# A change to a kernel

A Trainium2 kernel in raw Bass. Each change is traced through the code before it is run; then its result is given, and at the end why.

## The inputs

The reference program's inputs, by name, type and shape:

~~~text
L0_attn_x: float32 [16, 256, 128]
L0_attn_W_el: float32 [128, 24]
L0_attn_b_el: float32 [24]
L0_attn_W_le: float32 [24, 128]
L0_attn_b_le: float32 [128]
L0_ffn_router_w: float32 [64, 128]
L0_ffn_e_bias: float32 [64]
L0_ffn_Wg: float32 [64, 128, 64]
L0_ffn_Wu: float32 [64, 128, 64]
L0_ffn_Wd: float32 [64, 64, 128]
L0_ffn_SWg: float32 [128, 128]
L0_ffn_SWu: float32 [128, 128]
L0_ffn_SWd: float32 [128, 128]
~~~

## The kernel

This version passes the check below. Parts that the changes do not touch are left out, as marked.

~~~python
from contextlib import ExitStack
import concourse.bass as bass
from concourse import mybir
ALU = mybir.AluOpType
ACT = mybir.ActivationFunctionType
AX = mybir.AxisListType
F32 = mybir.dt.float32
F32R = mybir.dt.float32r
BF16 = mybir.dt.bfloat16
I32 = mybir.dt.int32
P = 128
D = 128
CODE = 24
CHECK = 12
NE = 64
# ... lines 16 to 19 left out
PAIR = 2
# ... lines 21 to 57 left out
XW = X_COEF + NE
NS = 4
def recurrent_block_kernel(nc, x, const, sort_const, w_el, wle_pad, bel_col, router_t, e_bias, wgu, wd, shared, out):
    T = x.shape[0]
# ... lines 62 to 66 left out
    BLK = 512
# ... lines 68 to 70 left out
    SEG = 2 * BLK
    ST = SEG // P
# ... lines 73 to 77 left out
    rank_dram = nc.dram_tensor("coef_by_rank_sorted", [NE + PAIR + 32, T], F32).ap()
    moe_dram = nc.dram_tensor("moe_rows", [T, D], F32).ap()
    moe_rows = moe_dram.rearrange("(p j) e -> p (j e)", j=NT)
    with ExitStack() as ctx:
        def sb(name, shape, dt=F32):
            return ctx.enter_context(nc.sbuf_tensor(name, shape, dt))
        def sem(name):
            return ctx.enter_context(nc.semaphore(name))
# ... lines 86 to 127 left out
        sums = sb("sums", [1, 8])
        mean = sb("mean", [1, 8])
        cnt = sb("cnt", [1, 8])
        lns = sb("lns", [1, 8])
        dimc = sb("dimc", [P, 2])
        ang = sb("ang", [P, 16])
        cel = sb("cel", [P, CODE])
        hb_bf = sb("hb_bf", [P, P], BF16)
        wb_bf = sb("wb_bf", [P, P], BF16)
        s_t = sb("s_t", [P, T])
        (corr, wle_sb, wle_h, wle_l, cel_h, cel_l, dft_f, circ, circ_h, circ_l) = shared_place([
            ("corr", [P, 2 * BLK], F32R), ("wle_sb", [P, 4 * D], F32), ("wle_h", [P, 4 * D], F32R),
            ("wle_l", [P, 4 * D], F32R), ("cel_h", [P, 4, D], F32R), ("cel_l", [P, 4, D], F32R),
            ("dft_f", [P, D], F32), ("circ", [P, D], F32), ("circ_h", [P, D], F32R), ("circ_l", [P, D], F32R)])
        raw_gu = [sb(f"raw_gu{b}", [P, 2 * D]) for b in range(2)]
        raw_wd = [sb(f"raw_wd{b}", [P, D]) for b in range(2)]
        gu_h = [sb(f"gu_h{b}", [P, 2 * D], F32R) for b in range(2)]
        gu_l = [sb(f"gu_l{b}", [P, 2 * D], F32R) for b in range(2)]
        wd_h = [sb(f"wd_h{b}", [P, D], F32R) for b in range(2)]
        wd_l = [sb(f"wd_l{b}", [P, D], F32R) for b in range(2)]
        yb = sb("yb", [P, SEG])
        coef_s = [sb("coef_s", [P, BLK]), flat[:, 2 * ST * XW + SEG:2 * ST * XW + SEG + BLK]]
        spare = sb("spare", [P, 2 * P])
        rt_h = sb("rt_h", [P, NE], F32R)
        rt_l = sb("rt_l", [P, NE], F32R)
        score, hi4, lo4, wsel = shared_place([
            ("score", [P, NT, NE], F32), ("hi4", [P, RT * NG, 4], F32), ("lo4", [P, RT * NG, 4], F32),
            ("wsel", [P, RT, NE], F32)])
        y_a = sb("y_a", [P, T])
        sfc = sb("sfc", [P, NT, NE])
        hi2, lo2, lo2b, top1, sec1, sec2, gsx, gtop, gtaken, gmask, etop = shared_place([
            ("hi2", [P, RT * NG, 2], F32), ("lo2", [P, RT * NG, 2], F32), ("lo2b", [P, RT * NG, 2], F32),
            ("top1", [P, RT * NG], F32), ("sec1", [P, RT * NG], F32), ("sec2", [P, RT * NG], F32),
            ("gsx", [P, RT, TOPG + NG], F32), ("gtop", [P, RT, 8], F32), ("gtaken", [P, RT, TOPG + NG], F32),
            ("gmask", [P, RT * NG], F32), ("etop", [P, RT, 8], F32)])
        wa_h = [sb(f"wa_h{b}", [P, 3 * D], F32R) for b in range(3)]
        wa_l = [sb(f"wa_l{b}", [P, 3 * D], F32R) for b in range(3)]
        wsum = sb("wsum", [P, RT])
        winv = sb("winv", [P, RT])
        coef, bits, syn, sgn, pat = shared_place([
            ("coef", [P, NT, NE], F32), ("bits", [P, 2 * BLK], BF16), ("syn", [P, 2 * BLK], BF16),
            ("sgn", [P, 2 * BLK], BF16), ("pat", [P, 2 * BLK], BF16)])
        hh_all = sb("hh_all", [P, 4 * BLK], F32R)
        hl_all = sb("hl_all", [P, 4 * BLK], F32R)
        coef_t = sfc[:, :, :].rearrange("p (c t) e -> p c (t e)", c=NCH)
        cb_s = [sfc[:, b * CT * 2:(b + 1) * CT * 2, :].rearrange("p t e -> p (t e)") for b in range(2)]
        uses = sb("uses", [P, NCH])
        warm = sb("warm", [P, 1])
        u_int = sb("u_int", [P, 1], I32)
        ukey = sb("ukey", [P, 1])
        above = sb("above", [P, NE])
        rank = sb("rank", [P, 1])
        place = sb("place", [P, 2 * NE])
        order = sb("order", [1, 3 * NPAIR], I32)
        level = sb("level", [P, NT])
        level_at = sb("level_at", [P, NT])
        in_row = sb("in_row", [P, n_g])
        starts = sb("starts", [P, n_g])
        jump = sb("jump", [P, LV])
        behind = sb("behind", [P, NT])
        pos_f = sb("pos_f", [P, NT])
        pos = sb("pos", [P, NT], I32)
        over = sb("over", [1, NS * n_g])
        depth = sb("depth", [1, 8])
        depths = sb("depths", [1, 1], I32)
        ids = sb("ids", [P, NT], I32)
        zeros = sb("zeros", [P, NE])
        zero_w = sb("zero_w", [P, P], F32R)
        WP = 3 * D
        sw_h = sb("sw_h", [P, WP], F32R)
        sw_l = sb("sw_l", [P, WP], F32R)
        raw_a = [sb(f"raw_a{b}", [P, WP]) for b in range(2)]
        sraw = raw_a[1]
        cb_a = [sb(f"cb_a{b}", [P, SEG]) for b in range(3)]
        sg_all = sb("sg_all", [P, 2 * BLK])
        sgc_all = sb("sgc_all", [P, 2 * BLK])
        sg = [sg_all[:, b * BLK:(b + 1) * BLK] for b in range(2)]
        sgc = [sgc_all[:, b * BLK:(b + 1) * BLK] for b in range(2)]
        hh = [hh_all[:, b * BLK:(b + 1) * BLK] for b in range(4)]
        hl = [hl_all[:, b * BLK:(b + 1) * BLK] for b in range(4)]
# ... lines 208 to 213 stand in the diff
        cst_in = sem("cst_in")
        rt_in = sem("rt_in")
        small_in = sem("small_in")
        srt_in = sem("srt_in")
        dve_step = sem("dve_step")
        act_step = sem("act_step")
        pool_step = sem("pool_step")
        zero_ready = sem("zero_ready")
        ones_ready = sem("ones_ready")
        bel_ready = sem("bel_ready")
        var_ready = sem("var_ready")
        std_ready = sem("std_ready")
        rstd_ready = sem("rstd_ready")
        xn_dve_ready = sem("xn_dve_ready")
        xn_act_ready = sem("xn_act_ready")
        xt_ready = sem("xt_ready")
        xh_ready = sem("xh_ready")
        xfull_ready = sem("xfull_ready")
        xl_ready = sem("xl_ready")
        rt_h_ready = sem("rt_h_ready")
        rt_l_ready = sem("rt_l_ready")
        logit_ready = sem("logit_ready")
        score_ready = sem("score_ready")
        sfc_ready = sem("sfc_ready")
        mm_ready = sem("mm_ready")
        mm_turned = sem("mm_turned")
        den_ready = sem("den_ready")
        blk_ready = sem("blk_ready")
        sums_ready = sem("sums_ready")
        cnt_ready = sem("cnt_ready")
        ln_ready = sem("ln_ready")
        dim_ps_ready = sem("dim_ps_ready")
        dimc_ready = sem("dimc_ready")
        ang_ready = sem("ang_ready")
        sin_ready = sem("sin_ready")
        dftf_ready = sem("dftf_ready")
        circ_ps_ready = sem("circ_ps_ready")
        circ_ready = sem("circ_ready")
        circ_h_ready = sem("circ_h_ready")
        circ_l_ready = sem("circ_l_ready")
        cel_ps_ready = sem("cel_ps_ready")
        cel_ready = sem("cel_ready")
        cel_h_ready = sem("cel_h_ready")
        cel_l_ready = sem("cel_l_ready")
        hbwb_ready = sem("hbwb_ready")
        wle_h_ready = sem("wle_h_ready")
        wle_l_ready = sem("wle_l_ready")
        lat_ready = sem("lat_ready")
        bits_ready = sem("bits_ready")
        syn_ps_ready = sem("syn_ps_ready")
        syn_ready = sem("syn_ready")
        wt_ps_ready = sem("wt_ps_ready")
        pat_ready = sem("pat_ready")
        diff_ready = sem("diff_ready")
        corr_ready = sem("corr_ready")
        s_ps_ready = sem("s_ps_ready")
        s_ready = sem("s_ready")
        winv_ready = sem("winv_ready")
        coef_ready = [sem(f"coef_ready{r}") for r in range(2)]
        coeft_ps_ready = sem("coeft_ps_ready")
        coeft_ready = sem("coeft_ready")
        coeft_out = [sem(f"coeft_out{c}") for c in range(NCH)]
        used_ps_ready = sem("used_ps_ready")
        key_ready = sem("key_ready")
        row_ready = sem("row_ready")
        place_ready = sem("place_ready")
        order_ps_ready = sem("order_ps_ready")
        order_ready = sem("order_ready")
        sw_h_ready = sem("sw_h_ready")
        sw_l_ready = sem("sw_l_ready")
        by_rank_ps_ready = sem("by_rank_ps_ready")
        by_rank_ready = sem("by_rank_ready")
        reach_ready = sem("reach_ready")
        totals_ready = sem("totals_ready")
        pos_ready = sem("pos_ready")
        depth_ready = sem("depth_ready")
        rows_out = sem("rows_out")
        xr_in = [sem(f"xr_in{b}") for b in range(2)]
# ... lines 292 to 298 stand in the diff
        misc_full = sem("misc_full")
        raw_a_in = [sem(f"raw_a_in{b}") for b in range(2)]
        wa_h_ready = sem("wa_h_ready")
        wa_l_ready = sem("wa_l_ready")
        cb_a_in = [sem(f"cb_a_in{b}") for b in range(3)]
        raw_gu_in = [sem(f"raw_gu_in{b}") for b in range(2)]
        raw_wd_in = [sem(f"raw_wd_in{b}") for b in range(2)]
        gu_h_ready = sem("gu_h_ready")
        gu_l_ready = sem("gu_l_ready")
        wd_h_ready = sem("wd_h_ready")
        wd_l_ready = sem("wd_l_ready")
        cb_s_in = [sem(f"cb_s_in{b}") for b in range(2)]
        gu_ready = sem("gu_ready")
        silu_ready = sem("silu_ready")
        sgc_ready = sem("sgc_ready")
        h_ready = sem("h_ready")
        hh_ready = sem("hh_ready")
        hl_ready = sem("hl_ready")
        down_done = sem("down_done")
        y_free = sem("y_free")
        yr_ready = [sem(f"yr_ready{b}") for b in range(2)]
        yr_out = [sem(f"yr_out{b}") for b in range(2)]
        moe_in = [sem(f"moe_in{s}") for s in range(NS)]
        summed = sem("summed")
        sum_ready = sem("sum_ready")
        gate_ready = sem("gate_ready")
        gs_ready = sem("gs_ready")
        res_ready = sem("res_ready")
        res_out = [sem(f"res_out{i}") for i in range(4)]
        block = ctx.enter_context(nc.Block())
        listing = y_ps[:, 3, :]
        extremes_t = y_ps[0:1, 0, 0:2 * P].rearrange("p (i n) -> p i n", i=2)
        S_BANK = (2, 3, 0, 1, 0, 1, 2, 3)
        g_bank = gu_ps[:, 0, :]
        misc = gu_ps[:, 3, :]
        def y_bank(b):
            return gu_ps[:, 1 + b, :]
        def u_bank(q):
            return y_ps[:, q, :]
        END_BANKS = (misc, u_bank(0), u_bank(1), u_bank(2), u_bank(3), g_bank)
        def bank_of(what):
            return END_BANKS[AT_END.index(what) % len(END_BANKS)] if what in AT_END else misc
        RANK_BANK = (gu_ps[:, 1, :], gu_ps[:, 2, :], gu_ps[:, 3, :], y_ps[:, 2, :])
        def tile(buf, j):
            return buf[:, j * D:(j + 1) * D]
        def xn_tile(j):
            return xc[:, j, 0:D]
        def columns(s, b):
            return slice(s * SEG + b * BLK, s * SEG + (b + 1) * BLK)
        def block_columns(k):
            return slice(k * BLK, (k + 1) * BLK)
        first_units = [(s, b, p) for s in range(NS) for p in (None, *FIRST[s]) for b in range(2)]
        second_units = [(s, b, p) for s in range(NS) for p in SECOND[s] for b in range(2)]
        N1, N2 = len(first_units), len(second_units)
        begin_1 = [first_units.index((s, 0, None)) for s in range(NS)] + [N1]
        begin_2 = [second_units.index((s, 0, SECOND[s][0])) for s in range(NS)] + [N2]
        cb_uses = [(1, s, p) for s in range(NS) for p in FIRST[s]] + [(2, s, p) for s in range(NS) for p in SECOND[s]]
        cb_use = {what: a for a, what in enumerate(cb_uses)}
        n_uses_1 = sum(len(FIRST[s]) for s in range(NS))
        def weigher(n):
            if first_units[n][2] is None:
                return None
            return "pool" if n < 4 or n >= N1 - 4 else "dve"
        def weighed(n):
            return sum(weigher(i) == "pool" for i in range(n + 1))
        BEHIND = N1 - weighed(N1 - 1)
        LAST_DVE = 8
        SHARING = (2, 3)
        def not_pool(s, u):
            return BEHIND + 2 * sum(o < s for o in SHARING) + (min(u, 2) if s in SHARING else 0)
        TURN_AT = ({0: ("coef", 1), 1: ("x", 1, 0), 2: ("coef", 2), 3: ("x", 1, 1)},
                   {0: ("x", 2, 0), 1: ("coef", 3), 2: ("x", 2, 1), 3: ("y", 0, 0)},
                   {0: ("x", 3, 0), 1: ("y", 0, 1), 2: ("x", 3, 1), 3: ("y", 1, 0)},
                   {0: ("y", 1, 1), 3: ("y", 2, 0)},
                   {0: ("y", 2, 1), 2: ("y", 3, 0), 3: ("y", 3, 1)})
        turns = [("coef", 0), ("x", 0, 0), ("x", 0, 1)] + [what for at in TURN_AT for what in at.values()]
        AT_UNIT = {12: ("add", 0), 13: ("add", 1), 14: ("back", 0), 15: ("back", 1)}
        AT_END = [("add", 2), ("add", 3), ("add", 4), ("add", 5), ("back", 2), ("back", 3),
                ("add", 6), ("add", 7), ("back", 4), ("back", 5), ("back", 6), ("back", 7)]
        turns += list(AT_UNIT.values()) + AT_END
# ... lines 379 to 401 left out
        def _(sp):
# ... lines 403 to 405 left out
                if g == 5:
                    sp.dma_start(cst[:, :], const).then_inc(cst_in, 16)
                    sp.dma_start(rt_sb[:, :], router_t).then_inc(rt_in, 16)
            for dst, src in ((wel_sb, w_el), (wle_sb, wle_pad), (bel_sb, bel_col), (sraw, shared)):
                sp.dma_start(dst[:, :], src).then_inc(small_in, 16)
            sp.dma_start(eb_sb[:, :], e_bias.to_broadcast([P, NE])).then_inc(small_in, 16)
            sp.dma_start(srt[:, :], sort_const).then_inc(srt_in, 16)
            sp.wait_ge(zero_ready, 1)
            sp.dma_start(rank_dram[NE:NE + PAIR, :].rearrange("r (q n) -> (r q) n", n=NE), zeros[:, :])\
              .then_inc(zero_rows_out, 16)
            by_tile = coef_dram.rearrange("e (c t a p) -> e c t a p", c=NCH, a=2, p=P)
            for c in range(NCH):
                sp.wait_ge(coeft_ready, c + 1)
                for a in range(2):
                    sp.dma_start(by_tile[:, c, :, a, :],
                                 coef_t[a * NE:(a + 1) * NE, c, :].rearrange("e (t p) -> e t p", p=P)
                                 ).then_inc(coeft_out[c], 16)
            sp.wait_ge(order_ready, 1)
            def experts(k):
                return [sp.value_load(order[0:1, PAIR * k + m:PAIR * k + m + 1], min_val=0, max_val=NE - 1)
                        for m in range(PAIR)]
            def load_a_weights(i, chosen):
                to = raw_a[i % 2]
                gate_up = to[:, 0:2 * D].rearrange("p (what m i) -> p m what i", what=2, m=PAIR)
                for m, e in enumerate(chosen):
                    pick = bass.ds(e, 1)
                    sp.dma_start(gate_up[:, m], wgu[pick].rearrange("a h w i -> (a h) w i")).then_inc(raw_a_in[i % 2], 16)
                    sp.dma_start(to[m * DI:(m + 1) * DI, 2 * D:3 * D],
                                 wd[pick].rearrange("a i h -> (a i) h")).then_inc(raw_a_in[i % 2], 16)
            def load_a_coefs(a, chosen, s):
                for m, e in enumerate(chosen):
                    sp.dma_start(cb_a[a % 3][m * DI:(m + 1) * DI, :],
                                 coef_dram[bass.ds(e, 1), s * SEG:(s + 1) * SEG].to_broadcast([DI, SEG])
                                 ).then_inc(cb_a_in[a % 3], 16)
            def load_gate_up(chosen, b):
                for m, e in enumerate(chosen):
                    sp.dma_start(raw_gu[b][:, m * D:(m + 1) * D],
                                 wgu[bass.ds(e, 1)].rearrange("a h w i -> (a h) (w i)")).then_inc(raw_gu_in[b], 16)
            def load_down(chosen, b):
                for m, e in enumerate(chosen):
                    sp.dma_start(raw_wd[b][m:P:PAIR, :],
                                 wd[bass.ds(e, 1)].rearrange("a i h -> (a i) h")).then_inc(raw_wd_in[b], 16)
            def load_s_coefs(s, j, b):
                sp.dma_start(cb_s[b], rank_dram[bass.ds(j * PAIR + PA * PAIR, PAIR), s * SEG:(s + 1) * SEG].unsqueeze(0)
                             .to_broadcast([DI, PAIR, SEG])).then_inc(cb_s_in[b], 16)
            def first_done(a):
                _, s, p = cb_uses[a]
                return first_units.index((s, 1, p)) + 1
            def coefs_of_use(a):
                _, s, p = cb_uses[a]
                if a >= 3:
                    sp.wait_ge(h_ready, first_done(a - 3))
                load_a_coefs(a, chosen[p], s)
            chosen = [experts(0)]
            load_a_weights(0, chosen[0])
            for c in range(NCH):
                sp.wait_ge(coeft_out[c], 32)
            coefs_of_use(0)
            chosen.append(experts(1))
            load_a_weights(1, chosen[1])
            coefs_of_use(1)
            chosen.append(experts(2))
            sp.wait_ge(wa_l_ready, 1)
            load_a_weights(2, chosen[2])
            coefs_of_use(2)
            chosen.append(experts(3))
            sp.wait_ge(wa_l_ready, 2)
            load_a_weights(3, chosen[3])
            begin = experts(PA)
            load_gate_up(begin, 0)
            second = experts(PA + 1)
            load_gate_up(second, 1)
            load_down(begin, 0)
            load_down(second, 1)
            coefs_of_use(3)
            chosen.append(experts(4))
            coefs_of_use(4)
            sp.wait_ge(wa_l_ready, 3)
            load_a_weights(4, chosen[4])
            for a in range(5, n_uses_1 - 2):
# ... lines 486 to 492 stand in the diff
                rows = rows_dram[s * SEG:(s + 1) * SEG].rearrange("(p t) e -> p t e", t=ST)
                sp.dma_start(xr[s % 2], rows[:, :, 0:X_COEF]).then_inc(xr_in[s % 2], 16)
            def load_row_coefs(s):
                if s >= 2:
                    sp.wait_ge(coef_s_ready, s - 1)
# ... lines 498 to 509 stand in the diff
            def pair_behind(s, i):
                more = (doubles[s] + (16 - i)) // 18
                return experts_at(more * (i * 2 + 2) + PA)
            third = pair_behind(0, 0)
            carried = [sp.alloc_register(f"carried{m}") for m in range(PAIR)]
            def carry(chosen):
                for to, e in zip(carried, chosen):
                    sp.reg_mov(to, e)
            carry(third)
            sp.wait_ge(gu_l_ready, 2)
            load_gate_up(third, 0)
            for a in range(n_uses_1 - 2, n_uses_1):
                coefs_of_use(a)
            sp.wait_ge(rows_out, 16 * NT)
            load_row_coefs(0)
            load_rows(0)
# ... lines 526 to 538 stand in the diff
                def use(j, i, n):
                    b = (j - 2 * i) if isinstance(i, int) else j
                    ahead_of = n + (2 * b - 2)
                    at = j if isinstance(i, int) else i * 2 + j
                    if isinstance(i, int) and (at == 2 and s in SHARING or at == 0 and s - 1 in SHARING):
                        sp.wait_ge(h_ready, ahead_of)
                    else:
                        own = not (isinstance(i, int) and i == 0)
                        sp.wait_ge(sgc_ready, ahead_of - not_pool(s if own else s - 1, 2))
                    load_s_coefs(s, at, b)
# ... lines 549 to 561 stand in the diff
                    sp.wait_ge(gu_l_ready, n - (N1 - 2))
                    load_gate_up(more, 0)
                    use(j + 1, i, n)
                    sp.wait_ge(wd_l_ready, n - N1)
                    load_down(odd, 1)
                    carry(more)
                if s > 0:
                    double(0, n0)
                if s == 1:
                    load_rows(3)
                if s == NS - 1:
                    for a in range(n_uses_1, n_uses_1 + 3):
                        coefs_of_use(a)
                def nested(i):
                    with sp.If(doubles[s] > i):
                        double(i, sp.snap(n0 + 4 * i, min_val=N1 + 4, max_val=N1 + 4 * 80))
                        if i < 3:
                            nested(i + 1)
                        else:
                            later_doubles(sp, n0, doubles[s], lambda n, i: double(i, n), 4)
                nested(1)
            for s in range(NS):
                segment(s)
            end = first[NS]
            sp.wait_ge(gu_l_ready, end - N1)
            load_gate_up(second, 1)
            def later_b_coefs(p):
                _, s, i = cb_uses[n_uses_1 + p]
                done = 2 * (p - 3) + 2
                if done <= LAST_DVE:
                    sp.wait_ge(h_ready, end + done)
                else:
                    sp.wait_ge(sgc_ready, end + (done - LAST_DVE - not_pool(NS, 0)))
                load_a_coefs(n_uses_1 + p, chosen[i], s)
            def store(k):
                sp.wait_ge(res_ready, k + 1)
                sp.dma_start(out_rows[:, block_columns(k)], res[k % 4]).then_inc(res_out[k % 4], 16)
            for p in range(3, N2 // 2 - 1):
                later_b_coefs(p)
            for b in range(2):
                sp.wait_ge(yr_out[b], 16 * NT // 2)
            for k in range(NB):
                sp.dma_start(moe_back[:, block_columns(k)], moe_rows[:, block_columns(k)]).then_inc(moe_in[k // 2], 16)
                if k == 1:
                    later_b_coefs(N2 // 2 - 1)
            for k in range(NB):
                store(k)
            for i in range(4):
                sp.wait_ge(res_out[i], 16 * NB // 4)
        @block.tensor
        def _(pe):
            def mm3(out_ap, lhs, rhs, start=True):
                (lh, ll), (rh, rl) = lhs, rhs
                pe.matmul(out_ap, ll, rh, start=start, stop=False, skip_group_check=True)
                pe.matmul(out_ap, lh, rl, start=False, stop=False, skip_group_check=True)
                return pe.matmul(out_ap, lh, rh, start=False, stop=True, skip_group_check=True)
            pe.wait_ge(cst_in, 16)
            def transposes(g):
                pe.wait_ge(xn_dve_ready, g + 1)
                pe.wait_ge(xn_act_ready, g + 1)
                if g >= 4:
                    pe.wait_ge(xfull_ready, g - 3)
                for t in range(TB):
                    last = pe.transpose(gu_ps[:, g % 4, t * P:(t + 1) * P], xn_tile(g * TB + t), ident)
                last.then_inc(xt_ready, 1)
            def logits(g):
                pe.wait_ge(xl_ready, g + 1)
                if g == 0:
                    pe.wait_ge(rt_l_ready, 1)
                for t in range(TB):
                    j = g * TB + t
                    at = j % CT * NE
                    last = mm3(y_ps[:, j // CT, at:at + NE], (tile(xh, j), tile(xl, j)), (rt_h[:, :], rt_l[:, :]))
                last.then_inc(logit_ready, 1)
            for g in range(4):
                transposes(g)
            for g in range(4):
                logits(g)
            for g in range(4, NB):
                transposes(g)
# ... lines 642 to 750 left out
            def gate_up(n, w, moving, at, q):
                if not (isinstance(n, int) and n == 0):
# ... lines 753 to 764 left out
            def taken_out(what):
                kind, i, *b = what
                if kind == "coef":
                    pe.wait_ge(coef_s_ready, i + 1)
# ... lines 769 to 924 left out
        def _(act):
# ... lines 926 to 971 left out
            for c in range(2, NCH):
                sigmoids(c)
            act.wait_ge(small_in, 80)
            act.activation(wle_h[:, :], wle_sb[:, :], ACT.Copy).then_inc(wle_h_ready, 1)
            act.activation(sw_h[:, :], sraw[:, :], ACT.Copy).then_inc(sw_h_ready, 1)
            act.wait_ge(dim_ps_ready, 1)
            act.activation(dimc[:, 0:1], gu_ps[:, 3, 0:1], ACT.Copy).then_inc(dimc_ready, 1)
            act.wait_ge(ang_ready, 1)
            act.activation(ang[:, 6:8], ang[:, 4:6], ACT.Sin).then_inc(sin_ready, 1)
            act.activation(warm[:, :], cst[:, C_ONE:C_ONE + 1], ACT.Silu)
            act.wait_ge(circ_ps_ready, 1)
            act.activation(circ[:, :], gu_ps[:, 3, 128:256], ACT.Copy).then_inc(circ_ready, 1)
            act.wait_ge(circ_ready, 1)
            act.activation(circ_h[:, :], circ[:, :], ACT.Copy).then_inc(circ_h_ready, 1)
            act.wait_ge(cel_ps_ready, 1)
            act.wait_ge(zero_ready, 1)
            act.activation(cel[:, :], gu_ps[:, 3, 256:256 + CODE], ACT.Copy).then_inc(cel_ready, 1)
            for q in range(4):
                last = act.activation(cel_h[:, q, 32 * q:32 * q + CODE], gu_ps[:, 3, 256:256 + CODE], ACT.Copy)
            last.then_inc(cel_h_ready, 1)
            def copy_coefs(c):
                act.wait_ge(coeft_ps_ready, c + 1)
                act.activation(coef_t[:, c, :], y_ps[:, c, :], ACT.Copy, accum_out=uses[:, c:c + 1])\
                   .then_inc(coeft_ready, 1)
            act.wait_ge(bel_ready, 1)
            for c in range(2):
                at = slice(c * BLK, (c + 1) * BLK)
                act.wait_ge(lat_ready, c + 1)
                then(act.activation(sgn[:, at], gu_ps[:, c, :], ACT.Sign, bias=bel_t[:, 0:1]))
                act.activation(bits[:, at], sgn[:, at], ACT.Relu).then_inc(bits_ready, 1)
            for c in range(2):
                act.wait_ge(syn_ps_ready, c + 1)
                act.activation(syn[:, c * BLK:(c + 1) * BLK], gu_ps[:, 2 + c, :], ACT.Sign).then_inc(syn_ready, 1)
            for c in range(2):
                act.wait_ge(wt_ps_ready, c + 1)
                act.activation(pat[:, c * BLK:(c + 1) * BLK], gu_ps[:, c, :], ACT.Sign,
                               bias=cst[:, C_PAT:C_PAT + 1]).then_inc(pat_ready, 1)
            copy_coefs(0)
            copy_coefs(1)
            for c in range(2):
                at = slice(c * BLK, (c + 1) * BLK)
                act.wait_ge(diff_ready, c + 1)
                act.activation(corr[:, at], pat[:, at], ACT.Square, scale=0.5).then_inc(corr_ready, 1)
            for g in range(NB):
                if g == 5:
                    copy_coefs(2)
                    copy_coefs(3)
                act.wait_ge(s_ps_ready, g + 1)
                act.activation(s_t[:, g * BLK:(g + 1) * BLK], gu_ps[:, S_BANK[g], :], ACT.Copy).then_inc(s_ready, 1)
            for c in range(NCH):
                act.wait_ge(by_rank_ps_ready, c + 1)
                act.activation(xc[:, c * CT:(c + 1) * CT, X_COEF:XW], RANK_BANK[c].rearrange("p (t e) -> p t e", e=NE),
                               ACT.Copy).then_inc(by_rank_ready, 1)
            def split_a(i, to):
                act.wait_ge(raw_a_in[i % 2], 64 * (i // 2 + 1))
                act.activation(wa_h[to][:, :], raw_a[i % 2][:, :], ACT.Copy).then_inc(wa_h_ready, 1)
            def split_gate_up(n, b):
                act.wait_ge(raw_gu_in[b], n * 8 - (8 * (N1 + 2 * b) - 64))
                act.wait_ge(gu_ready, n * 2 + 4)
                act.activation(gu_h[b][:, :].rearrange("p (w i m) -> p w i m", w=2, m=PAIR),
                               raw_gu[b][:, :].rearrange("p (m w i) -> p w i m", w=2, m=PAIR), ACT.Copy)\
                   .then_inc(gu_h_ready, 2)
            def split_down(n, b):
                act.wait_ge(raw_wd_in[b], n * 8 - (8 * (N1 + 2 * b) - 32))
                act.wait_ge(down_done, n - 2)
                act.activation(wd_h[b][:, :], raw_wd[b][:, :], ACT.Copy).then_inc(wd_h_ready, 2)
            def silu(n, b):
                act.wait_ge(gu_ready, n * 2 + 1)
                act.activation(sg[b], g_bank, ACT.Silu).then_inc(silu_ready, 1)
            def high(n, q):
                if not isinstance(n, int) or n >= 4:
                    act.wait_ge(down_done, n - 3)
                act.wait_ge(h_ready, n + 1)
                act.activation(hh[q], u_bank(q), ACT.Copy).then_inc(hh_ready, 1)
            def keep_sums(s, b, n):
                act.wait_ge(down_done, n + 1)
                if s > NS and b == 0:
                    act.wait_ge(misc_full, turn[("y", s - NS - 1, 1)] + 1)
                to = y_a[:, columns(s, b)] if s < NS else yb[:, b * BLK:(b + 1) * BLK]
                act.activation(to, y_bank(b), ACT.Copy).then_inc(y_free, 1)
# ... lines 1052 to 1059 stand in the diff
            def turned(what):
                kind, *of = what
                if kind == "coef":
                    copy_segment_coefs(*of)
                elif kind == "x":
                    high_segment(*of)
            for n in range(N1):
                s, b, p = first_units[n]
                m = n - begin_1[s]
                if n >= 2:
                    if weigher(n - 2) == "pool":
                        act.wait_ge(sgc_ready, weighed(n - 2))
                    else:
                        act.wait_ge(h_ready, n - 1)
                silu(n, b)
                if n in TURN_0:
                    turned(TURN_0[n])
                if n == 1:
                    split_a(0, 0)
                if s > 0 and m in (2, 3):
                    keep_sums(s - 1, m - 2, n - 4)
                if n >= 1:
                    high(n - 1, (n - 1) % 4)
                if n == 1:
                    split_a(1, 1)
                elif n == 3:
                    split_a(2, 2)
                elif n == SPLIT_AT:
                    act.wait_ge(raw_gu_in[0], 32)
                    act.activation(gu_h[0][:, :].rearrange("p (w i m) -> p w i m", w=2, m=PAIR),
                                   raw_gu[0][:, :].rearrange("p (m w i) -> p w i m", w=2, m=PAIR), ACT.Copy)\
                       .then_inc(gu_h_ready, 2)
                elif n == SPLIT_AT + 1:
                    act.wait_ge(raw_gu_in[1], 32)
                    act.activation(gu_h[1][:, :].rearrange("p (w i m) -> p w i m", w=2, m=PAIR),
                                   raw_gu[1][:, :].rearrange("p (m w i) -> p w i m", w=2, m=PAIR), ACT.Copy)\
                       .then_inc(gu_h_ready, 2)
            act.wait_ge(depth_ready, 1)
            first, doubles = segments(act)
            def double(n, s, extra, sums, opens=False):
                rest = not_pool(s, 2)
                act.wait_ge(sgc_ready, n - (1 + (not_pool(s - 1, 2) if opens else rest)))
                silu(n, 0)
                extra(0)
                high(n - 1, 3)
                split_down(n, 0)
                act.wait_ge(sgc_ready, n - (not_pool(s - 1, 2) if opens else rest))
                silu(n + 1, 1)
                extra(1)
                high(n, 0)
                split_gate_up(n, 0)
                if opens and s in SHARING:
                    act.wait_ge(h_ready, n + 1)
                else:
                    act.wait_ge(sgc_ready, n + (1 - rest))
                silu(n + 2, 0)
                extra(2)
                sums(0)
                high(n + 1, 1)
                split_down(n + 2, 1)
                if opens and s in SHARING:
                    act.wait_ge(h_ready, n + 2)
                else:
                    act.wait_ge(sgc_ready, n + (2 - rest))
                silu(n + 3, 1)
                sums(1)
                extra(3)
                high(n + 2, 2)
                split_gate_up(n + 2, 1)
            def segment(s):
                def extra(u):
                    if u in TURN_AT[s]:
                        turned(TURN_AT[s][u])
                double(first[s], s, extra, lambda b: keep_sums(NS + s - 1, b, first[s] + (b - 2)), True)
                if s == 1:
                    act.wait_ge(down_done, N1)
                    split_a(3, 0)
                    split_a(4, 1)
                later_doubles(act, first[s], doubles[s], lambda n, i: double(n, s, lambda u: None, lambda b: None))
            for s in range(NS):
# ... lines 1140 to 1468 left out
        def _(pool):
# ... lines 1470 to 1558 left out
            def weigh(n, b, cb):
                if not isinstance(n, int) or n >= 2:
# ... lines 1561 to 1706 left out
~~~

## The check

Each version is built for the chip and then run in the instruction-level simulator with its race detector on. The run must end, and the outputs must be finite and agree with the reference within bounds. A version can fail by a data race, a semaphore race, a deadlock, NaN or inf, wrong values, a read of memory that it has not written, or a refusal by the build. The simulator fills memory that was never written with NaN and refuses most reads of bytes that still belong to an earlier tile. The race detector takes semaphore waits and drains, with what follows from them, as order. Queue order serves between TensorE's matmuls and transposes, except in the row-tile case below; on another engine it does not order a compute instruction's write after an earlier compute instruction's read, whatever the distance. It also counts as data races, when nothing orders them, two engines on one PSUM bank and 32-partition quadrant, reads included; two matmuls from different row tiles of one tiling mode into one bank and quadrant; and two Pool instructions in which different Q7 cores both read or both write the same 16 partitions, the cores being counted from each operand's start partition. A wait on an engine's compute instruction covers its earlier compute instructions. Most reads of SBUF or PSUM bytes last written under another tensor's name are refused, padding included.

## Change 1, to the kernel above

~~~diff
--- before.py
+++ after.py
@@ -208,6 +208,7 @@
         ends = [sum(sc * sc for sc in SCALES[:i]) for i in range(len(SCALES))]
         beside = [sgc_all[0:1, a:b] for a, b in zip(ends, ends[1:])] + [sg_all[0:1, :]]
         res = [cb_s[i // 2][:, i % 2 * BLK:(i % 2 + 1) * BLK] for i in range(4)]
+        rank_by_tile = rank_dram[0:NE].rearrange("r (s i a p) -> r s i a p", s=NS, a=2, p=P)
         ident = cst[:, C_IDENT:C_IDENT + P]
         dft = cst[:, C_DFT:C_DFT + D]
         x_in = [sem(f"x_in{g}") for g in range(NB)]
@@ -292,7 +293,7 @@
         xr_coef_in = [sem(f"xr_coef_in{b}") for b in range(2)]
         zero_rows_out = sem("zero_rows_out")
         coef_s_ready = sem("coef_s_ready")
-        coef_s_out = sem("coef_s_out")
+        coef_s_out = [sem(f"coef_s_out{s}") for s in range(NS)]
         xs_h_ready = sem("xs_h_ready")
         xs_ready = sem("xs_ready")
         ids_ready = sem("ids_ready")
@@ -486,7 +487,6 @@
                 coefs_of_use(a)
             sp.wait_ge(depth_ready, 1)
             first, doubles = segments(sp)
-            rank_by_tile = rank_dram[0:NE].rearrange("r (s i a p) -> r s i a p", s=NS, a=2, p=P)
             def load_rows(s):
                 if s >= 2:
                     sp.wait_ge(ids_ready, s - 1)
@@ -498,12 +498,6 @@
                 rows = rows_dram[s * SEG:(s + 1) * SEG].rearrange("(p t) e -> p t e", t=ST)
                 sp.dma_start(xr_coef[s % 2].rearrange("p (t e) -> p t e", e=NE), rows[:, :, X_COEF:XW]
                              ).then_inc(xr_coef_in[s % 2], 16)
-            def store_coefs(s):
-                sp.wait_ge(coef_s_ready, s + 1)
-                for a in range(2):
-                    sp.dma_start(rank_by_tile[:, s, :, a, :],
-                                 coef_s[s % 2][a * NE:(a + 1) * NE, :].rearrange("r (i p) -> r i p", p=P)
-                                 ).then_inc(coef_s_out, 16)
             def experts_at(k):
                 return [sp.value_load(order[0:1, bass.ds(k * PAIR + m, 1)], min_val=0, max_val=NE - 1)
                         for m in range(PAIR)]
@@ -526,13 +520,11 @@
             load_row_coefs(1)
             load_rows(1)
             sp.wait_ge(zero_rows_out, 16)
-            store_coefs(0)
             load_row_coefs(2)
-            sp.wait_ge(coef_s_out, 32)
+            sp.wait_ge(coef_s_out[0], 32)
             load_s_coefs(0, 0, 0)
             load_s_coefs(0, 1, 1)
             load_rows(2)
-            store_coefs(1)
             load_row_coefs(3)
             def segment(s):
                 n0 = first[s]
@@ -549,13 +541,11 @@
                 def double(i, n):
                     j = 2 * i if isinstance(i, int) else 0
                     if isinstance(i, int) and i == 0:
-                        sp.wait_ge(coef_s_out, 32 * (s + 1))
+                        sp.wait_ge(coef_s_out[s], 32)
                     use(j, i, n)
                     odd = experts_at(i * 2 + (PA + 1)) if not isinstance(i, int) else experts(PA + 2 * i + 1)
                     sp.wait_ge(gu_l_ready, n - N1)
                     load_gate_up(odd, 1)
-                    if isinstance(i, int) and i == 0 and s + 1 < NS:
-                        store_coefs(s + 1)
                     sp.wait_ge(wd_l_ready, n - (N1 + 2))
                     load_down([sp.snap(e, min_val=0, max_val=NE - 1) for e in carried], 0)
                     more = pair_behind(s, i)
@@ -1052,8 +1042,13 @@
             def copy_segment_coefs(s):
                 act.wait_ge(misc_full, turn[("coef", s)] + 1)
                 if s > 1:
-                    act.wait_ge(coef_s_out, 32 * (s - 1))
+                    act.wait_ge(coef_s_out[s - 2], 32)
                 act.activation(coef_s[s % 2][:, :], misc, ACT.Copy).then_inc(coef_s_ready, 1)
+                act.wait_ge(coef_s_ready, s + 1)
+                for a in range(2):
+                    act.dma_start(rank_by_tile[:, s, :, a, :],
+                                  coef_s[s % 2][a * NE:(a + 1) * NE, :].rearrange("r (i p) -> r i p", p=P)
+                                  ).then_inc(coef_s_out[s], 16)
             def high_segment(s, b):
                 act.wait_ge(misc_full, turn[("x", s, b)] + 1)
                 act.activation(xs_h[s % 2][:, b * BLK:(b + 1) * BLK], misc, ACT.Copy).then_inc(xs_h_ready, 1)
~~~

### Trace

1. The hunks in order.
 - Line 208: `rank_by_tile` is built once beside `res`, from `rank_dram[0:NE]`.
 - Line 292: `coef_s_out` changes from one semaphore to a list of `NS` = 4.
 - Line 486: the old SP-local `rank_by_tile` goes.
 - Line 498: SP's `store_coefs` goes, with its wait `coef_s_ready >= s + 1` and its two DMAs.
 - Line 526: the calls `store_coefs(0)` and `store_coefs(1)` go, and the wait becomes `coef_s_out[0] >= 32`.
 - Line 549: `double` waits for `coef_s_out[s] >= 32` and no longer calls `store_coefs(s + 1)`.
 - Line 1052: ACT's `copy_segment_coefs` waits for `coef_s_out[s - 2]`, and after its copy waits for `coef_s_ready` and issues the two DMAs itself.

2. Names and shapes. `rank_dram` is defined before the `with` block and `NS`, `P`, `NE` are module constants, so the moved line finds all of them. Eight `S_BANK` entries of 512 columns and `NS * SEG` = 4 * 1024 give T = 4096. In `"r (s i a p) -> r s i a p"` with s=4, a=2, p=128, i is 4. The slice `[:, s, :, a, :]` is 64 x 4 x 128. The source `coef_s[s % 2][a * NE:(a + 1) * NE, :]` is 64 x 512, seen as 64 x 4 x 128. Both sides match, and partitions come from dim 0. Both sides are F32, so nothing is cast.

3. Is a DMA from ACT legal? The Trainium skill's DMA page gives SP and ACT the hardware descriptor path for plain copies, and this is an SBUF to DRAM copy without cast or accumulate. Runs are 128 fp32, so 64 * 4 = 256 runs per DMA, far below 65,535 per engine.

4. Does the semaphore count still fit? Counting the printed list: 58 up to `winv_ready`, 66 after `coeft_out` with NCH=4, 88 after the old `coef_s_out`, 109 after `cb_s_in`, 134 after `res_out`, and 8 `x_in` make 142. Three more give 145, plus whatever the block uses. That is below the 256 on the core, of which some are reserved, so there is likely room.

5. Does each store read a finished copy? The copy does `.then_inc(coef_s_ready, 1)`, then `act.wait_ge(coef_s_ready, s + 1)` precedes the DMAs. The turns run coef 0 in pass 1, coef 1 and coef 2 in `TURN_AT[0]` at u=0 and u=2, coef 3 in `TURN_AT[1]` at u=1. The counter is thus 1, 2, 3, 4 in that order, with ACT its only printed incrementer. For s=2 the wait needs 3, reached only by the s=2 copy. Queue order alone is not relied on.

6. Is `coef_s` overwritten during a store? Slot 0: s=0 then s=2, where ACT waits `coef_s_out[0] >= 32`. Slot 1: s=1 then s=3, with `coef_s_out[1] >= 32`. Two DMAs of 16 reach exactly 32, so both have landed. With separate semaphores, no completion of another segment can contribute to the count, which closes the semaphore race question too.

7. Could ACT block itself? At s=2 it waits for DMAs it issued at s=0, in pass 1. At s=3 it waits for those issued at `TURN_AT[0]` u=0. Both are earlier in its own stream and need nothing further from ACT or SP. SP's `coef_s_out[0]` wait depends on the pass-1 turn of ACT. The old code had SP waiting for `coef_s_ready` 1 at the same place, so that dependence is not new. No cycle appears.

8. Do the readers of `rank_dram` wait? `load_s_coefs(0, 0, 0)` and `load_s_coefs(0, 1, 1)` follow `coef_s_out[0] >= 32`. Segment 0 skips `double(0, n0)` and its nested doubles read the same segment-0 columns. Segments 1, 2, 3 open with `double(0, n0)`, which waits `coef_s_out[s] >= 32` before `use`. The zero rows at `NE:NE + PAIR` are still covered by `sp.wait_ge(zero_rows_out, 16)`. A store for s=1 beside reads of s=0 touches columns 1024 to 2047 against 0 to 1023, so they are disjoint.

9. Waits removed with the SP block: `coef_s_ready` >= 1, 2, 3, 4.
 - `load_row_coefs(2)` overwrites `xr_coef[0]` and carries its own `coef_s_ready >= 1`; `load_row_coefs(3)` carries `>= 2`. Those equal the lost ones.
 - `load_rows(2)` stands after `coef_s_out[0]` as before and carries `ids_ready >= 1`.
 - `load_rows(3)` used to follow the wait for 3. The xr slot 1 is last transposed for x (1, 1), at u=3 of segment 0, later than coef 2 at u=2. The old wait never covered it; `ids_ready >= 2` must. The incrementer is in left-out lines and is unchanged.

10. Does `double(0)` lose an order it needed? After the removed store come `load_down(..., 0)` under `wd_l_ready`, `load_gate_up(more, 0)` under `gu_l_ready`, and `use(j + 1)` under the `sgc_ready` branch. In segment 1 the lost value was 3, made in segment 0; in segment 2 it was 4, made in segment 1 at u=1. Raw buffers are protected by the low-half semaphores, whose producer needs the high half that ACT made. For `cb_s[1]` in segment 3, the last reader units n-2 and n-1 are weighed by Pool even when segment 2 had one double, since only its first two units are shared away. The `sgc_ready` wait serves them.

11. First write of `cb_s` over `sfc`, which also held `coef_t`. The old order came through `coef_s_ready` 1 and the stores. Now the DMAs are issued by ACT after that same wait, and SP waits for their completion, so ACT's earlier work is still before SP's load. The stores of `coef_t` were awaited by `coeft_out[c] >= 32`.

12. Late reuse of `flat`, where `coef_s[1]` lives: stores 1 and 3 are awaited by SP at the head of segments 1 and 3, and store 2 at segment 2. Every DMA has a waiter before SP reaches the end phase. PSUM use is untouched: `misc` is read by the same copy and released by the same `coef_s_ready` increment.

13. Weighing. No fault follows from the printed lines. The riskiest new access is ACT's DMA read of `coef_s[s % 2]` straight after its own copy; `act.wait_ge(coef_s_ready, s + 1)` closes it, and `act.wait_ge(coef_s_out[s - 2], 32)` closes the reuse. The remaining doubt is an order in left-out lines that leaned on SP's removed waits. The forecast is a pass.

Verdict before the run: it passes the check (chance of passing: 90 in 100).

### Result

The version passed the check. It also gave the right result on a Trainium2 chip.

## Why change 1 passed

A near version failed with a semaphore race:

~~~text
SemaphoreRace: Activation (I-6511) increments semaphore 195:coef_s_out from 32 to 48 and is not ordered after SP (I-559)'s wait for it >= 32, which can be met by Activation (I-6474) (incremented it to 16), Activation (I-6475) (incremented it to 32) and also by Activation (I-6475) (incremented it to 32) and this update: on hardware the wait may pass after either.
~~~

From that version to this one:

~~~diff
--- before.py
+++ after.py
@@ -294,5 +294,5 @@
         zero_rows_out = sem("zero_rows_out")
         coef_s_ready = sem("coef_s_ready")
-        coef_s_out = sem("coef_s_out")
+        coef_s_out = [sem(f"coef_s_out{s}") for s in range(NS)]
         xs_h_ready = sem("xs_h_ready")
         xs_ready = sem("xs_ready")
@@ -522,5 +522,5 @@
             sp.wait_ge(zero_rows_out, 16)
             load_row_coefs(2)
-            sp.wait_ge(coef_s_out, 32)
+            sp.wait_ge(coef_s_out[0], 32)
             load_s_coefs(0, 0, 0)
             load_s_coefs(0, 1, 1)
@@ -542,5 +542,5 @@
                     j = 2 * i if isinstance(i, int) else 0
                     if isinstance(i, int) and i == 0:
-                        sp.wait_ge(coef_s_out, 32 * (s + 1))
+                        sp.wait_ge(coef_s_out[s], 32)
                     use(j, i, n)
                     odd = experts_at(i * 2 + (PA + 1)) if not isinstance(i, int) else experts(PA + 2 * i + 1)
@@ -1043,5 +1043,5 @@
                 act.wait_ge(misc_full, turn[("coef", s)] + 1)
                 if s > 1:
-                    act.wait_ge(coef_s_out, 32 * (s - 1))
+                    act.wait_ge(coef_s_out[s - 2], 32)
                 act.activation(coef_s[s % 2][:, :], misc, ACT.Copy).then_inc(coef_s_ready, 1)
                 act.wait_ge(coef_s_ready, s + 1)
@@ -1049,5 +1049,5 @@
                     act.dma_start(rank_by_tile[:, s, :, a, :],
                                   coef_s[s % 2][a * NE:(a + 1) * NE, :].rearrange("r (i p) -> r i p", p=P)
-                                  ).then_inc(coef_s_out, 16)
+                                  ).then_inc(coef_s_out[s], 16)
             def high_segment(s, b):
                 act.wait_ge(misc_full, turn[("x", s, b)] + 1)
~~~

The break point is the move of the stores from SP to Activation. In the near version one `coef_s_out` counted all four segments. While SP issued the stores itself, `store_coefs(1)` stood after `sp.wait_ge(coef_s_out, 32)`, so segment 1 could not increment before that wait passed. Activation has no such order: it goes on to segment 1's DMAs, and the message shows one raising the count from 32 to 48 beside SP's wait for 32. That SP wait is likely the one before `load_s_coefs(0, 0, 0)`.

The rule is in the message: a wait must not be meetable by a different increment that is ordered neither after the wait nor after the increments it counted. The Trainium skill's DMA page gives the hardware side: a DMA's 16 arrives as separate engine completions, so two DMAs in flight on one semaphore can fill each other's count. SP could then read `rank_dram` before segment 0 has landed (not run on a chip). Activation's own `32 * (s - 1)` wait at s = 2, with segment 1's stores possibly in flight, has the same weakness by that page.

Here `.then_inc(coef_s_out[s], 16)` occurs twice per segment, so 32 on `coef_s_out[0]` needs exactly both of segment 0's DMAs. `sp.wait_ge(coef_s_out[s], 32)` and `act.wait_ge(coef_s_out[s - 2], 32)` are exact in the same way.

The trace in hindsight. The forecast was right. Step 6 decided it: separate semaphores, two DMAs of 16 each, 32 exactly; the near run confirms that a shared count fails. Step 4's 58, 66, 88, 109, 134, 142 and 145 recount correctly over the printed names; the message's id 195 for `coef_s_out` shows that numbering starts well above 0, and the build settles that three more fit. Steps 5 and 7 rest on left-out lines for where `TURN_0` places coef 0, and step 9 on those that increment `ids_ready`. The pass settles step 13's doubt about orders in left-out lines for the simulator, and the chip run gave the right result once.

To carry over. When DMA stores move to another engine's queue, check each wait on their shared completion semaphore: if the waiter no longer gates the next store and nothing orders that store's increments after the counted ones, later increments can meet the wait, and one semaphore per segment with an exact total removes that.
